# A change to a kernel

A Trainium2 kernel in raw Bass. Each change is traced through the code before it is run; then its result is given, and at the end why.

## The inputs

From the reference program:

~~~python
kernel_name = 'mk_cond_resid_d2_seqx_r4_64bf8c'
~~~

The reference program's inputs, by name, type and shape:

~~~text
x: float32 [16, 256, 512]
cond_2048: float32 [16, 512]
L0_cond_W_emb: float32 [512, 1024]
L0_cond_b_emb: float32 [1024]
L0_cond_g_norm: float32 [512]
L0_cond_W_qkv: float32 [512, 1536]
L0_cond_g_q: float32 [32]
L0_cond_g_k: float32 [32]
L0_cond_W_out: float32 [512, 512]
L1_cond_W_ih: float32 [512, 1536]
L1_cond_W_hh: float32 [512, 1536]
L1_cond_b_ih: float32 [1536]
L1_cond_b_hh: float32 [1536]
~~~

## The kernel

This version passes the check below. Parts that the changes do not touch are left out, as marked.

~~~python
from contextlib import ExitStack
import concourse.bass as bass
from concourse import mybir
F32 = mybir.dt.float32
F32R = mybir.dt.float32r
BF16 = mybir.dt.bfloat16
ALU = mybir.AluOpType
ACT = mybir.ActivationFunctionType
AXX = mybir.AxisListType.X
NB = 16
T = 256
D = 512
NH = 16
DH = 32
KC = 4
ST = 8
NT = T // ST
EPS = 1e-6
ADDR = 16512
class Sem:
    def __init__(self, handle):
        self.h = handle
        self.n = 0
    def up(self, k):
        self.n += k
        return (self, self.n)
class Queues:
    def __init__(self):
        self.q = {}
    def put(self, engine, fn, waits, sem, k):
        tok = sem.up(k) if sem is not None else None
        self.q.setdefault(engine, []).append((list(waits), fn, sem, k))
        return tok
    def emit(self, engine, eng):
        reached = {}
        for waits, fn, sem, k in self.q.get(engine, []):
            for tok in waits:
                if tok is None:
                    continue
# ... lines 40 to 43 left out
            ins = fn(eng)
            if sem is not None:
                ins.then_inc(sem.h, k)
def cond_resid_kernel(nc, x, cond, W_emb, b_emb, g_norm, W_qkv, g_q, g_k, W_out, W_ih, W_hh, b_ih, b_hh, out):
    gscr = nc.dram_tensor("gscr", [NT, 128, 4, 3, 128], F32, kind="Internal").ap()
    xscr = nc.dram_tensor("xscr", [T, NB, D], F32, kind="Internal").ap()
    with ExitStack() as ctx:
        def sem(name):
            return Sem(ctx.enter_context(nc.semaphore(name)))
        Q = Queues()
        def pe(fn, *waits, inc=None):
            return Q.put("pe", fn, waits, inc, 1)
        def dve(fn, *waits, inc=None):
            return Q.put("dve", fn, waits, inc, 1)
        def act(fn, *waits, inc=None):
            return Q.put("act", fn, waits, inc, 1)
        before = [None]
        def pool(fn, *waits, inc):
            before[0] = Q.put("pool", fn, [before[0], *waits], inc, 1)
            return before[0]
        def dma(dst, src, *waits, inc):
            return Q.put("sp", lambda e: e.dma_start(dst, src), waits, inc, 16)
        arena = ctx.enter_context(nc.sbuf_tensor("arena", [128, 207 * 1024 // 4], F32))
        base = [ADDR]
        def sb(name, shape, dt=F32):
            n = 2 if dt == BF16 else 4
            for k in shape[1:]:
                n *= k
            h = nc.alloc_sbuf_tensor_at(name, shape, dt, offset=base[0])
            base[0] += (n + 31) // 32 * 32
            assert base[0] <= ADDR + 207 * 1024, name
            return h[:]
        ident = sb("ident", [128, 128])
        Aff = sb("Aff", [128, KC, NB])
        Shf = sb("Shf", [128, KC, NB])
        condT = sb("condT", [128, KC, NB])
        vT = sb("vT", [128, 14])
        gqs = sb("gqs", [128, 1])
# ... lines 82 to 94 left out
        bsum = sb("bsum", [128, 128], BF16)
        bias = sb("bias", [128, 3 * D])
# ... lines 97 to 99 left out
        a_st = base[0]
        st = [(sb(f"kst{e}", [128, 4, 2, KC, 128], F32R), sb(f"qst{e}", [128, 4, 2, KC, 128], F32R)) for e in range(2)]
        a_kh = base[0]
        kh, kl, qh, ql = (sb(n, [128, 2, KC, 128], F32R) for n in ("kh", "kl", "qh", "ql"))
        a_xf = base[0]
        xf = sb("xf", [128, KC, T])
        a_xh = base[0]
        xh = sb("xh", [128, KC, T], F32R)
        xl = sb("xl", [128, KC, T], F32R)
        a_xb = base[0]
        xb = sb("xb", [128, 2, D])
        raw = sb("raw", [128, 2, D])
        wout = sb("wout", [128, KC, D])
        oT = sb("oT", [128, 2, KC, T])
        xres = sb("xres", [128, 2, D])
        x1s = sb("x1s", [128, 2, D])
        V = sb("V", [128, 2, 2, D])
        sq = sb("sq", [128, 2, D])
        P = sb("P", [128, 2, 4, T])
        PT = sb("PT", [128, 4, 2, 128])
        base[0] = a_st
        wemb = sb("wemb", [128, KC, 2 * D])
        wstage = sb("wstage", [128, KC, 3 * D])
        cnat = sb("cnat", [NB, D])
        vnat = sb("vnat", [14, 128])
        assert base[0] <= a_kh
        base[0] = a_w
        whh = sb("whh", [128, KC, 3 * D])
        wih = sb("wih", [128, KC, 3 * D])
        assert base[0] <= a_st
        GI = sb("GI", [128, 2, ST, 4, 128])
        assert base[0] <= a_st + 2 * 16384
        base[0] = a_kh
        nat = sb("nat", [128, 2, 3 * D])
        x1T = sb("x1T", [128, 2, KC, 128])
        assert base[0] <= a_xf
        x1n = sb("x1n", [128, 2, D])
        assert base[0] <= a_xh
        outG = sb("outG", [128, 2, ST, 128])
        assert base[0] <= a_xb
        hG = sb("hG", [128, 2, 128])
        hT = sb("hT", [128, 128])
        bhn = sb("bhn", [128, 128])
        v_r, v_u, v_v, v_w, v_n, v_z, v_d = (sb(f"v{k}", [128, 128]) for k in range(7))
        assert base[0] <= a_xb + 8192
        bhh = outG.rearrange("p e s f -> p (e s f)")[:, 0:3 * D]
        ps = ctx.enter_context(nc.psum_tensor("ps", [128, 8, 512], F32))
        pS = [ps[:, 2 * e:2 * e + 2, :].rearrange("p a (j t) -> p (a j) t", t=T) for e in range(2)]
        pP = ps[:, 4:6, :].rearrange("p a (j k t) -> p (a j) k t", j=2, k=2)
        pO = [ps[:, 6, 128 * e:128 * e + 128] for e in range(2)]
        pR = [ps[:, 6, 256 + 128 * e:384 + 128 * e] for e in range(2)]
        pM = ps[:, 7, :]
        (s_lc, s_lwe, s_lw, s_lwo, s_x, s_xr, s_id, s_cT, s_cTs, s_ss, s_aff, s_ws, s_wi, s_ssx, s_rx, s_xs, s_xT, s_xn,
         s_xh, s_xlo, s_qkv, s_raw, s_sq, s_red, s_rq, s_nrm, s_qT, s_qTs, s_kTs, s_kst, s_qst, s_v, s_S, s_mx, s_ex, s_ri,
         s_rb, s_P, s_pa, s_pd, s_rT, s_pv, s_o, s_op, s_x1) = (
            sem(n) for n in ("s_lc s_lwe s_lw s_lwo s_x s_xr s_id s_cT s_cTs s_ss s_aff s_ws s_wi s_ssx s_rx s_xs s_xT s_xn "
# ... lines 156 to 158 left out
        xtok = {}
        def x_load(b):
            xtok["x"] = dma(xb, x[b].rearrange("(i p) d -> p i d", p=128), xtok.get("xT"), inc=s_x)
        x_load(0)
        dma(cnat, cond, inc=s_lc)
        dma(vnat[0:8, :], b_emb.rearrange("(c p) -> c p", p=128), inc=s_lc)
        dma(vnat[8:12, :], g_norm.rearrange("(c p) -> c p", p=128), inc=s_lc)
        for j in range(4):
            dma(vnat[12:13, 32 * j:32 * j + 32], g_q.rearrange("(o p) -> o p", o=1), inc=s_lc)
            t_cs = dma(vnat[13:14, 32 * j:32 * j + 32], g_k.rearrange("(o p) -> o p", o=1), inc=s_lc)
        t_we = dma(wemb, W_emb.rearrange("(c p) n -> p c n", p=128), inc=s_lwe)
        t_wl = [dma(wstage[:, :, g * D:(g + 1) * D], W_qkv[:, g * D:(g + 1) * D].rearrange("(c p) n -> p c n", p=128), inc=s)
                for g, s in ((1, s_lw), (0, sem("s_lw0")), (2, sem("s_lw2")))]
        t_wo = dma(wout, W_out.rearrange("(c p) n -> p c n", p=128), inc=s_lwo)
        t_id0 = pool(lambda e: e.memset(ident, 0.0), inc=s_id)
        t_id = pool(lambda e: e.affine_select(out=ident, in_=ident, compare_op=ALU.not_equal, fill=1.0,
                                              base=0, pattern=[[-1, 128]], channel_multiplier=1), t_id0, inc=s_id)
        t_mh = pool(lambda e: e.memset(mh, -0.5), inc=s_id)
        def x_square(b):
            for i in range(2):
                r = sqn[0] % 2
                sqn[0] += 1
                xtok["ssx"] = act(lambda e, i=i, r=r: e.activation(sq[:, r, :], xb[:, i, :], ACT.Square,
                                                                   accum_out=ssx[:, i:i + 1]),
                                  xtok["x"], sqfree.get(r), xtok.get("rx"), inc=s_ssx)
                sqfree[r] = xtok["ssx"]
            t = pool(lambda e: e.tensor_scalar(msx, ssx, 1.0 / D, EPS, ALU.mult, ALU.add),
                     xtok["ssx"], xtok.get("rx"), inc=s_rx)
            xtok["rx"] = pool(lambda e: e.tensor_tensor(rx, msx, mh[:, 0:2], ALU.pow),
                              t, t_mh, xtok.get("xs"), inc=s_rx)
        def x_scale(b):
            for i in range(2):
                xtok["xs"] = dve(lambda e, i=i: e.tensor_scalar(xb[:, i, :], xb[:, i, :], rx[:, i:i + 1], None, ALU.mult),
                                 xtok["rx"], inc=s_xs)
        misc = {"free": []}
        def x_transpose(b, half):
            v = pM.rearrange("p (c t) -> p c t", c=2)
            waits = [xtok["xs"], t_id, *misc["free"]]
            for k in range(2):
                for i in range(2):
                    c = 2 * half + k
                    last = k == 1 and i == 1
                    tok = pe(lambda e, k=k, i=i, c=c: e.transpose(v[:, k, 128 * i:128 * i + 128],
                                                                  xb[:, i, 128 * c:128 * c + 128], ident),
                             *waits, inc=s_xT if last else None)
            if half:
                xtok["xT"] = tok
# ... lines 206 to 217 left out
        sqfree = {}
        rawn = [0]
        rawfree = {}
# ... lines 221 to 223 left out
        stok = {}
        used = {}
        def project(b, i, g):
            waits = [xtok["xn"], t_ws[g], *misc["free"]]
            m = slice(128 * i, 128 * i + 128)
            n = slice(g * D, (g + 1) * D)
            for c in range(KC):
                for k, (xp, wp) in enumerate(((xh, wqh), (xl, wqh), (xh, wql))):
                    tok = pe(lambda e, c=c, k=k, xp=xp, wp=wp: e.matmul(pM, xp[:, c, m], wp[:, c, n],
                                                                        start=(c == 0 and k == 0),
                                                                        stop=(c == KC - 1 and k == 2)),
                             *waits, inc=s_qkv if (c, k) == (KC - 1, 2) else None)
            xtok["qkv"] = tok
            if g == 2:
# ... lines 238 to 257 left out
        def normalize(b, i, g):
            r, t1, t5 = gtok[(b, i, g)]
            rv = raw[:, r, :].rearrange("p (h d) -> p h d", d=DH)
            t6 = dve(lambda e: e.tensor_tensor(rv, rv, rq[:, r, :].unsqueeze(2).to_broadcast([128, NH, DH]), ALU.mult),
                     t1, t5, inc=s_nrm)
            redfree[("n", r)] = t6
            gtok[(b, i, g)] = (r, t6)
        def turn(b, i, g):
            r, t6 = gtok.pop((b, i, g))
            v = pM.rearrange("p (c t) -> p c t", c=KC)
            waits = [t6, t_id, *misc["free"]]
            for c in range(KC):
                tok = pe(lambda e, c=c: e.transpose(v[:, c, :], raw[:, r, 128 * c:128 * c + 128], ident),
                         *waits, inc=s_qT if c == KC - 1 else None)
            rawfree[r] = tok
            if g == 0:
# ... lines 274 to 282 left out
        def stack(b, g):
            for r in range(4):
                src = ((qh, ql)[r // 2], (kh, kl)[r % 2])[g]
                for j in range(4):
                    t = dma(st[b % 2][1 - g][32 * r:32 * r + 32, j].bitcast(F32), src[32 * j:32 * j + 32].bitcast(F32), gtok[("t", g)],
                            used.get(("S", b - 2)), *t_pre, inc=(s_qst, s_kst)[g])
            stok["qk"[g]] = t
            ready.setdefault(b, []).append(t)
        NU = NB * 8
        at = {}
        def unit(U):
            return U // 8, U % 4, (U % 8) // 4
        def a_scores(U):
            b, c, i = unit(U)
            e2 = U % 2
            kst, qst = st[b % 2]
            for j in range(4):
                tok = pe(lambda e, j=j: e.matmul(pS[e2][:, j, :], qst[:, j, i, c, :], kst[:, j, :, c, :],
                                                 start=True, stop=True),
                         *ready[b], at.get(("ex", U - 2)), inc=s_S if j == 3 else None)
            at[("S", U)] = tok
            if U % 8 == 7:
                used[("S", b)] = tok
            at[("mx", U)] = dve(lambda e: e.tensor_reduce(nmx[:, e2, :], pS[e2], AXX, ALU.max, negate=True),
                                tok, at.get(("ex", U - 2)), inc=s_mx)
        def a_exp(U):
            e2 = U % 2
            for j in range(4):
                tok = act(lambda e, j=j: e.activation(P[:, e2, j, :], pS[e2][:, j, :], ACT.Exp, bias=nmx[:, e2, j:j + 1],
                                                      accum_out=rsum[:, e2, j:j + 1]),
                          at[("mx", U)], at.get(("T", U - 2)), at.get(("ri", U - 2)), inc=s_ex if j == 3 else None)
            at[("ex", U)] = tok
            at[("ri", U)] = dve(lambda e: e.reciprocal(rinv[:, e2, :], rsum[:, e2, :]), tok, at.get(("rb", U - 2)), inc=s_ri)
            at[("rb", U)] = dve(lambda e: e.tensor_copy(rB[:, e2, :].rearrange("p (j d) -> p j d", j=4),
                                                        rinv[:, e2, :].unsqueeze(2).to_broadcast([128, 4, DH])),
                                at[("ri", U)], at.get(("rT", U - 2)), inc=s_rb)
        def a_turn(U):
            e2 = U % 2
            for j in range(4):
                for k in range(2):
# ... lines 323 to 330 left out
            at[("pd", U)] = dve(lambda e: e.tensor_copy(PT[:, 2:4, :, :], pP[:, 2:4, :, :]), at[("T", U)],
                                at.get(("pv", U - 1)), inc=s_pd)
            at[("rc", U)] = act(lambda e: e.copy(rTs[:, e2, :], pR[e2]), at[("rT", U)], at.get(("o", U - 2)), inc=s_pa)
        def a_out(U):
            b, c, i = unit(U)
            e2 = U % 2
            for k in range(2):
                for j in range(4):
                    h = 4 * c + j
                    tok = pe(lambda e, j=j, k=k, h=h: e.matmul(pO[e2][32 * j:32 * j + 32, :],
                                                               V[:, b % 2, k, 32 * h:32 * h + 32], PT[:, j, k, :],
                                                               start=(k == 0), stop=(k == 1)),
                             at[("rc", U)], at[("pd", U)], at.get(("o", U - 1)),
                             inc=s_pv if (j, k) == (3, 1) else None)
            at[("pv", U)] = tok
            if U % 8 == 7:
                used[("pv", b)] = tok
            at[("o", U)] = dve(lambda e: e.tensor_tensor(oT[:, b % 2, c, 128 * i:128 * i + 128], pO[e2], rTs[:, e2, :],
                                                         ALU.mult),
                               tok, at[("rc", U)], used.get(("op", b - 2, i)), inc=s_o)
        def r_load(b):
            xtok["r"] = dma(xres, x[b].rearrange("(i p) d -> p i d", p=128), used.get(("x1", b - 1)), inc=s_xr)
        def out_proj(b, i):
            waits = [at[("o", 8 * b + 4 * i + 3)], t_wi, *misc["free"]]
            for c in range(KC):
                tok = pe(lambda e, c=c: e.matmul(pM, oT[:, b % 2, c, 128 * i:128 * i + 128], wout[:, c, :],
                                                 start=(c == 0), stop=(c == KC - 1)),
                         *waits, inc=s_op if c == KC - 1 else None)
            used[("op", b, i)] = tok
            t = dve(lambda e: e.tensor_tensor(x1s[:, i, :], pM, xres[:, i, :], ALU.add), tok, xtok["r"],
                    used.get(("xo", i)), inc=s_x1)
            misc["free"] = [t]
            if i:
                used[("x1", b)] = t
            used[("xo", i)] = dma(xscr[128 * i:128 * i + 128, b, :], x1s[:, i, :], t, inc=s_xo[i])
# ... lines 366 to 424 left out
        def slots(b):
            n, m = b + 1, b + 2
            s = {k: [] for k in range(16)}
            def place(k, f, *a):
                s[k].append(lambda: f(*a))
            if m < NB:
# ... lines 431 to 443 left out
            place(3, r_load, b)
            place(11, out_proj, b, 0)
            if m < NB:
                place(6, x_square, m)
                place(10, x_scale, m)
                place(12, x_transpose, m, 0)
                place(14, x_transpose, m, 1)
            if m == NB:
                place(13, b_load)
            if n == NB:
                place(1, b_clear)
                place(8, b_prepare)
                place(12, first_turn)
                for g in range(3):
                    place(13 + g, first_gate, g)
            return s
        (s_bl, s_bb, s_bz, s_b0, s_bn, s_bias, s_lwh, s_lwi, s_1T, s_1c, s_g, s_gb, s_rn, s_z, s_tr, s_u, s_w, s_n, s_d,
         s_tz, s_h, s_hc, s_og) = (
            sem(n) for n in ("s_bl s_bb s_bz s_b0 s_bn s_bias s_lwh s_lwi s_1T s_1c s_g s_gb s_rn s_z s_tr s_u s_w s_n s_d "
                             "s_tz s_h s_hc s_og").split())
        s_xl, s_st, s_gl, s_out = ([sem(f"{n}{e}") for e in range(2)] for n in ("s_xl", "s_st", "s_gl", "s_out"))
        bt = {}
        t_P = []
        F = [ps[:, 3, :], ps[:, 4, :], ps[:, 5, :]]
        ffree = {}
        gn = [0]
        x_v = xscr.rearrange("(t s) b d -> t (s b) d", s=ST)
        def t_xo(tt):
            i = tt // (NT // 2)
            return (s_xo[i], s_xo[i].n)
        def load_x1(tt):
            bt[("xl", tt)] = dma(x1n[:, tt % 2, :], x_v[tt], t_xo(tt), *bt["E"], bt.get(("1T", tt - 2)), inc=s_xl[tt % 2])
        def f_turn(tt, bank=F[2], free=()):
            v = bank.rearrange("p (c t) -> p c t", c=KC)
            for c in range(KC):
                tok = pe(lambda e, c=c: e.transpose(v[:, c, :], x1n[:, tt % 2, 128 * c:128 * c + 128], ident),
                         bt[("xl", tt)], bt.get(("1c", tt - 1)), *(free or t_P), inc=s_1T if c == KC - 1 else None)
            bt[("1T", tt)] = tok
            bt[("1c", tt)] = act(lambda e: e.copy(x1T[:, tt % 2, :, :], v), tok, bt.get(("gi", tt - 2)), inc=s_1c)
            if 2 <= tt + 2 < NT:
                load_x1(tt + 2)
        def f_gate(tt, g, h, c):
            if (h, c) == (0, 0):
                bt["gb"] = gn[0] % 2
                gn[0] += 1
            k = bt["gb"]
            last = (h, c) == (1, KC - 1)
            n = slice(256 * h, 256 * h + 256)
            tok = pe(lambda e: e.matmul(F[k][:, n], x1T[:, tt % 2, c, :], wih[:, c, g * D + 256 * h:g * D + 256 * h + 256],
                                        start=(c == 0), stop=(c == KC - 1)),
                     bt[("1c", tt)], bt["wi"], *ffree.get(k, t_P), inc=s_g if last else None)
            if last:
                ffree[k] = [store_gate(tt, g, F[k], tok)]
        def store_gate(tt, g, bank, tok):
            t = dve(lambda e: e.tensor_tensor(nat[:, tt % 2, g * D:(g + 1) * D], bank, bias[:, g * D:(g + 1) * D], ALU.add),
                    tok, bt["bias"], bt.get(("st", tt - 2)), inc=s_gb)
            bt[("st", tt)] = dma(gscr[tt, :, :, g, :], nat[:, tt % 2, g * D:(g + 1) * D].rearrange("p (j f) -> p j f", j=4),
                                 t, inc=s_st[tt % 2])
            if g == 2:
                bt[("gi", tt)] = tok
                if ("used", tt - 2) in bt or tt < 2:
                    load_g(tt)
            return t
        def first_turn():
            load_x1(0)
            load_x1(1)
            f_turn(0, pM, misc["free"])
            misc["free"] = [bt[("1c", 0)]]
        def first_gate(g):
            waits = [bt[("1c", 0)], bt["wi"], *misc["free"]]
            for c in range(KC):
                tok = pe(lambda e, c=c: e.matmul(pM, x1T[:, 0, c, :], wih[:, c, g * D:(g + 1) * D],
                                                 start=(c == 0), stop=(c == KC - 1)),
                         *waits, inc=s_g if c == KC - 1 else None)
            misc["free"] = [store_gate(0, g, pM, tok)]
        def load_g(tt):
            v = gscr[tt].rearrange("(s b) j g f -> j b s (g f)", s=ST)
            w = xscr.rearrange("(t s) b (j f) -> t j b s f", s=ST, j=4)
            waits = [bt["gz"], *bt.get(("used", tt - 2), [])]
            for j in range(4):
                dma(GI[32 * j:32 * j + 16, tt % 2, :, 3, :], w[tt, j], t_xo(tt), *waits, inc=s_gl[tt % 2])
            for j in range(4):
                bt[("gl", tt)] = dma(GI[32 * j:32 * j + 16, tt % 2, :, 0:3, :].rearrange("p s g f -> p s (g f)"), v[j],
                                     bt[("st", tt)], *waits, inc=s_gl[tt % 2])
        def b_load():
            t_E = bt["E"] = [stok["k"], stok["q"], xtok["qkv"]]
            dma(bias, b_ih.rearrange("(o n) -> o n", o=1).to_broadcast([128, 3 * D]), inc=s_bl)
            bt["bl"] = dma(bhh, b_hh.rearrange("(o n) -> o n", o=1).to_broadcast([128, 3 * D]), *t_E, inc=s_bl)
            t_bz = pool(lambda e: e.memset(bhn, 0.0), *t_E, inc=s_bz)
            t_hz = pool(lambda e: e.memset(hG, 0.0), inc=s_bz)
            for k in range(3):
                bt["bb"] = dma(bhn[32 * k:32 * k + 4, :], b_hh[2 * D:3 * D].rearrange("(j f) -> j f", j=4), t_bz, inc=s_bb)
            for j in range(4):
                bt["h0"] = dma(hG[32 * j:32 * j + 16, 1, :], cond[:, 128 * j:128 * j + 128], t_hz, inc=s_b0)
            bt["wi"] = dma(wih, W_ih.rearrange("(c p) n -> p c n", p=128), *t_E, inc=s_lwi)
            for j in range(4):
                bt["wh"] = dma(whh[32 * j:32 * j + 32, :, :],
                               W_hh[128 * j:128 * j + 128, :].rearrange("(c f) n -> f c n", c=KC), *t_E, inc=s_lwh)
        def b_clear():
            bt["gz"] = pool(lambda e: e.memset(GI, 0.0), used[("S", NB - 2)], inc=s_bz)
        def b_prepare():
            bt["bias"] = dve(lambda e: e.tensor_tensor(bias[:, 0:2 * D], bias[:, 0:2 * D], bhh[:, 0:2 * D], ALU.add),
                             bt["bl"], inc=s_bias)
            parts = [v_r, v_u, v_v]
            rest = [bhn, v_w, v_n]
            t = bt["bb"]
            for k in range(3):
                pk = parts[k].bitcast(BF16)[:, 0:128]
                t = dve(lambda e, k=k, pk=pk: e.tensor_copy(pk, rest[k]), t, inc=s_bn)
                if k < 2:
                    t = dve(lambda e, k=k, pk=pk: e.tensor_tensor(rest[k + 1], rest[k], pk, ALU.subtract), t, inc=s_bn)
            t = dve(lambda e: e.memset(bsum, 0.0), t, inc=s_bn)
            t2 = dve(lambda e: e.memset(selb, 0.0), t, inc=s_bn)
            for k in range(3):
                pk = parts[k].bitcast(BF16)[:, 0:128]
                q = slice(32 * k, 32 * k + 32)
                dve(lambda e, q=q, pk=pk: e.tensor_copy(bsum[q, :], pk[q, :]), t2, inc=s_bn)
                bt["bn"] = dve(lambda e, q=q, k=k: e.tensor_copy(selb[q, :].rearrange("p (j m) -> p j m", j=4),
                                                                 ident[q, 32 * k:32 * k + 4].unsqueeze(2)
                                                                 .to_broadcast([32, 4, 32])), t2, inc=s_bn)
            bt[("hc", -1, 0)] = bt[("hc", -1, 1)] = dve(lambda e: e.transpose(hT, hG[:, 1, :]), bt["h0"], inc=s_hc)
            bt[("h", -1)] = bt["h0"]
        a_scores(0)
        a_exp(0)
        for U in range(NU):
            b = U // 8
            s = slots(b)
            u = U % 8
            if U + 1 < NU:
                a_scores(U + 1)
            if U:
# ... lines 575 to 577 left out
            a_turn(U)
            if U + 1 < NU:
                a_exp(U + 1)
            for f in s[2 * u + 1]:
                f()
        a_out(NU - 1)
        out_proj(NB - 1, 1)
        t_P[:] = [at[("ex", NU - 1)], at[("pa", NU - 1)], at[("pd", NU - 1)], at[("o", NU - 1)]]
        def inject(t):
            pe(lambda e: e.matmul(ps[:, 0, 0:128], ident, GI[:, (t // ST) % 2, t % ST, 0, :], start=True, stop=False,
                                  skip_group_check=True),
               bt[("gl", t // ST)], bt.get(("v", t - 1)), *(t_P if t == 0 else []))
            pe(lambda e: e.matmul(ps[:, 1, 0:128], ident, GI[:, (t // ST) % 2, t % ST, 1, :], start=True, stop=False,
                                  skip_group_check=True), bt.get(("tz", t - 1)))
            pe(lambda e: e.matmul(ps[:, 0, 128:256], selb, bsum, start=False, stop=False, skip_group_check=True), bt["bn"])
        whg = whh.rearrange("p c (g n) -> p c g n", g=3)
        p_n = ps[:, 0, 128:256]
        def step(t, fill):
            tt, s = t // ST, t % ST
            e2 = tt % 2
            gi = GI[:, e2, s, :, :]
            hp, hn = hG[:, (t + 1) % 2, :], hG[:, t % 2, :]
            for c in range(KC):
                for j in range(4):
                    t_rn = pe(lambda e, c=c, j=j: e.matmul(ps[32 * j:32 * j + 32, 0, 0:256], hT[:, 32 * c:32 * c + 32],
                                                           whg[:, c, 0:3:2, 128 * j:128 * j + 128],
                                                           start=False, stop=(c == KC - 1), skip_group_check=True),
                              bt[("hc", t - 1, c // 2)], bt["wh"], inc=s_rn if (c, j) == (KC - 1, 3) else None)
            for c in range(KC):
                for j in range(4):
                    t_zz = pe(lambda e, c=c, j=j: e.matmul(ps[32 * j:32 * j + 32, 1, 0:128], hT[:, 32 * c:32 * c + 32],
                                                           whg[:, c, 1, 128 * j:128 * j + 128],
                                                           start=False, stop=(c == KC - 1), skip_group_check=True),
                              inc=s_z if (c, j) == (KC - 1, 3) else None)
            bt[("tr", t)] = act(lambda e: e.activation(v_r, ps[:, 0, 0:128], ACT.Tanh, scale=0.5), t_rn, bt.get(("v", t - 1)),
                                inc=s_tr)
            k2 = [slice(64 * k, 64 * k + 64) for k in range(2)]
            tv, tw, tn, td, te, th = ([None] * 2 for _ in range(6))
            for k, q in enumerate(k2):
                tv[k] = dve(lambda e, q=q: e.scalar_tensor_tensor(out=v_v[:, q], in0=v_r[:, q], scalar=1.0, in1=p_n[:, q],
                                                                  op0=ALU.add, op1=ALU.mult), bt[("tr", t)], inc=s_u)
            bt[("v", t)] = tv[1]
            for k, q in enumerate(k2):
                tw[k] = dve(lambda e, q=q: e.scalar_tensor_tensor(out=v_w[:, q], in0=v_v[:, q], scalar=0.5, in1=gi[:, 2, q],
                                                                  op0=ALU.mult, op1=ALU.add), tv[k], bt.get(("n", t - 1)),
                            inc=s_w)
            for k, q in enumerate(k2):
                tn[k] = act(lambda e, q=q: e.activation(v_n[:, q], v_w[:, q], ACT.Tanh), tw[k], bt.get(("h", t - 1)), inc=s_n)
            bt[("n", t)] = tn[1]
            bt[("tz", t)] = act(lambda e: e.activation(v_z, ps[:, 1, 0:128], ACT.Tanh, scale=0.5), t_zz, bt.get(("h", t - 1)),
                                inc=s_tz)
            for k, q in enumerate(k2):
                td[k] = dve(lambda e, q=q: e.tensor_tensor(v_d[:, q], hp[:, q], v_n[:, q], ALU.subtract), tn[k],
                            bt[("h", t - 1)], inc=s_d)
# ... lines 632 to 634 left out
            for k, q in enumerate(k2):
                th[k] = dve(lambda e, q=q: e.scalar_tensor_tensor(out=hn[:, q], in0=v_d[:, q], scalar=0.5, in1=v_n[:, q],
                                                                  op0=ALU.mult, op1=ALU.add), te[k], bt.get(("og", t - 2)),
                            inc=s_h)
            bt[("h", t)] = th[1]
            if t < T - 1:
                for k, q in enumerate(k2):
                    bt[("hc", t, k)] = dve(lambda e, q=q: e.transpose(hT[:, q], hn[:, q]), th[k], t_zz, inc=s_hc)
            for f in fill:
                f()
            bt[("og", t)] = pool(lambda e: e.tensor_tensor(outG[:, e2, s, :], hn, gi[:, 3, :], ALU.add), bt[("h", t)],
                                 bt[("gl", tt)], bt["bias"], bt.get(("out", tt - 2)), inc=s_og)
            if s == ST - 1:
                o_v = out.rearrange("b (t s) (j f) -> t j b s f", s=ST, j=4)
                for j in range(4):
                    bt[("out", tt)] = dma(o_v[tt, j], outG[32 * j:32 * j + 16, e2, :, :], bt[("og", t)], inc=s_out[e2])
                bt[("used", tt)] = [bt[("og", t)], bt[("h", t)]]
                if ("gi", tt + 2) in bt:
                    load_g(tt + 2)
            if t < T - 1:
                inject(t + 1)
        def pieces(tt):
            p = [lambda g=g, h=h, c=c: f_gate(tt, g, h, c) for g in range(3) for h in range(2) for c in range(KC)]
            return [lambda: (f_turn(tt), p[0]())] + p[1:]
# ... lines 659 to 668 left out
        def _(eng):
            Q.emit("sp", eng)
            for z in (*s_out, *s_st, *s_xo):
                eng.wait_ge(z.h, z.n)
        @block.tensor
        def _(eng):
            Q.emit("pe", eng)
        @block.vector
        def _(eng):
            Q.emit("dve", eng)
        @block.scalar
        def _(eng):
            Q.emit("act", eng)
        @block.gpsimd
        def _(eng):
            Q.emit("pool", eng)
_INS = ['x', 'cond_2048', 'L0_cond_W_emb', 'L0_cond_b_emb', 'L0_cond_g_norm', 'L0_cond_W_qkv', 'L0_cond_g_q',
        'L0_cond_g_k', 'L0_cond_W_out', 'L1_cond_W_ih', 'L1_cond_W_hh', 'L1_cond_b_ih', 'L1_cond_b_hh']
_OUTS = [((16, 256, 512), 'float32')]
def kernel(**inputs):
# ... lines 689 to 694 left out
    for name in _INS:
        a = _np.ascontiguousarray(inputs[name])
        arrays[f"in_{name}_dram"] = a
        args.append(nc.dram_tensor(f"in_{name}_dram", a.shape, _mybir.dt.from_np(a.dtype), kind="ExternalInput").ap())
    for i, (shape, dtype) in enumerate(_OUTS):
        dt = _mybir.dt.from_np(_np.dtype(dtype))
        args.append(nc.dram_tensor(f"out_{i}_dram", shape, dt, kind="ExternalOutput").ap())
# ... lines 702 to 706 left out
~~~

## The check

Each version is built for the chip and then run in the instruction-level simulator with its race detector on. The run must end, and the outputs must be finite and agree with the reference within bounds. A version can fail by a data race, a semaphore race, a deadlock, NaN or inf, wrong values, a read of memory that it has not written, or a refusal by the build. The simulator fills memory that was never written with NaN and refuses most reads of bytes that still belong to an earlier tile.

## Change 1, to the kernel above

~~~diff
--- before.py
+++ after.py
@@ -45,7 +45,7 @@
             if sem is not None:
                 ins.then_inc(sem.h, k)
 def cond_resid_kernel(nc, x, cond, W_emb, b_emb, g_norm, W_qkv, g_q, g_k, W_out, W_ih, W_hh, b_ih, b_hh, out):
-    gscr = nc.dram_tensor("gscr", [NT, 128, 4, 3, 128], F32, kind="Internal").ap()
+    gscr = nc.dram_tensor("gscr", [NT, 128, 4, 5, 128], F32, kind="Internal").ap()
     xscr = nc.dram_tensor("xscr", [T, NB, D], F32, kind="Internal").ap()
     with ExitStack() as ctx:
         def sem(name):
@@ -74,6 +74,7 @@
             assert base[0] <= ADDR + 207 * 1024, name
             return h[:]
         ident = sb("ident", [128, 128])
+        identr = sb("identr", [128, 128], F32R)
         Aff = sb("Aff", [128, KC, NB])
         Shf = sb("Shf", [128, KC, NB])
         condT = sb("condT", [128, KC, NB])
@@ -109,12 +110,15 @@
         a_xb = base[0]
         xb = sb("xb", [128, 2, D])
         raw = sb("raw", [128, 2, D])
+        a_wo = base[0]
         wout = sb("wout", [128, KC, D])
         oT = sb("oT", [128, 2, KC, T])
         xres = sb("xres", [128, 2, D])
         x1s = sb("x1s", [128, 2, D])
         V = sb("V", [128, 2, 2, D])
+        a_sq = base[0]
         sq = sb("sq", [128, 2, D])
+        a_P = base[0]
         P = sb("P", [128, 2, 4, T])
         PT = sb("PT", [128, 4, 2, 128])
         base[0] = a_st
@@ -123,26 +127,47 @@
         cnat = sb("cnat", [NB, D])
         vnat = sb("vnat", [14, 128])
         assert base[0] <= a_kh
+        base[0] = a_P
+        bhh = sb("bhh", [128, 3 * D])
+        rest = [sb(f"rest{k}", [128, 128]) for k in range(3)]
+        parts = [sb(f"part{k}", [128, 128], BF16) for k in range(3)]
         base[0] = a_w
         whh = sb("whh", [128, KC, 3 * D])
-        wih = sb("wih", [128, KC, 3 * D])
+        wih_h = sb("wih_h", [128, KC, 3 * D], F32R)
         assert base[0] <= a_st
-        GI = sb("GI", [128, 2, ST, 4, 128])
-        assert base[0] <= a_st + 2 * 16384
+        wst = sb("wst", [128, KC, 3 * D])
+        base[0] = a_st
+        wih_l = sb("wih_l", [128, KC, 3 * D], F32R)
+        x1h, x1l = (sb(n, [128, 2, KC, 128], F32R) for n in ("x1h", "x1l"))
+        a_st1 = a_st + 2 * 16384
+        assert base[0] <= a_st1
+        base[0] = a_st1
+        GI1 = sb("GI1", [128, ST, 6, 128], F32R)
+        outG = sb("outG", [128, 2, ST, 128])
+        assert base[0] <= a_kh
         base[0] = a_kh
-        nat = sb("nat", [128, 2, 3 * D])
-        x1T = sb("x1T", [128, 2, KC, 128])
-        assert base[0] <= a_xf
-        x1n = sb("x1n", [128, 2, D])
-        assert base[0] <= a_xh
-        outG = sb("outG", [128, 2, ST, 128])
-        assert base[0] <= a_xb
+        GI0 = sb("GI0", [128, ST, 6, 128], F32R)
+        a_nat = [base[0], a_wo]
+        nat0 = sb("nat0", [128, 5, D])
+        x1n0 = sb("x1n0", [128, D])
+        assert base[0] <= a_wo
+        base[0] = a_wo
+        nat1 = sb("nat1", [128, 5, D])
+        v_r, v_v, v_w, v_n, v_z, v_d = (sb(f"v{k}", [128, 128]) for k in range(6))
+        assert base[0] <= a_wo + 16384
+        nat = [nat0, nat1]
+        base[0] = a_nat[0]
+        natr0 = sb("natr0", [128, 4, D], F32R)
+        base[0] = a_nat[1]
+        natr1 = sb("natr1", [128, 4, D], F32R)
+        natr = [natr0, natr1]
+        GI = [GI0, GI1]
+        base[0] = a_sq
         hG = sb("hG", [128, 2, 128])
         hT = sb("hT", [128, 128])
-        bhn = sb("bhn", [128, 128])
-        v_r, v_u, v_v, v_w, v_n, v_z, v_d = (sb(f"v{k}", [128, 128]) for k in range(7))
-        assert base[0] <= a_xb + 8192
-        bhh = outG.rearrange("p e s f -> p (e s f)")[:, 0:3 * D]
+        x1n1 = sb("x1n1", [128, D])
+        x1n = [x1n0, x1n1]
+        assert base[0] <= a_P
         ps = ctx.enter_context(nc.psum_tensor("ps", [128, 8, 512], F32))
         pS = [ps[:, 2 * e:2 * e + 2, :].rearrange("p a (j t) -> p (a j) t", t=T) for e in range(2)]
         pP = ps[:, 4:6, :].rearrange("p a (j k t) -> p (a j) k t", j=2, k=2)
@@ -173,6 +198,7 @@
         t_id0 = pool(lambda e: e.memset(ident, 0.0), inc=s_id)
         t_id = pool(lambda e: e.affine_select(out=ident, in_=ident, compare_op=ALU.not_equal, fill=1.0,
                                               base=0, pattern=[[-1, 128]], channel_multiplier=1), t_id0, inc=s_id)
+        t_idr = pool(lambda e: e.tensor_copy(identr, ident), t_id, inc=s_id)
         t_mh = pool(lambda e: e.memset(mh, -0.5), inc=s_id)
         def x_square(b):
             for i in range(2):
@@ -310,7 +336,7 @@
             for j in range(4):
                 tok = act(lambda e, j=j: e.activation(P[:, e2, j, :], pS[e2][:, j, :], ACT.Exp, bias=nmx[:, e2, j:j + 1],
                                                       accum_out=rsum[:, e2, j:j + 1]),
-                          at[("mx", U)], at.get(("T", U - 2)), at.get(("ri", U - 2)), inc=s_ex if j == 3 else None)
+                          at[("mx", U)], at.get(("T", U - 2), bt["bn"]), at.get(("ri", U - 2)), inc=s_ex if j == 3 else None)
             at[("ex", U)] = tok
             at[("ri", U)] = dve(lambda e: e.reciprocal(rinv[:, e2, :], rsum[:, e2, :]), tok, at.get(("rb", U - 2)), inc=s_ri)
             at[("rb", U)] = dve(lambda e: e.tensor_copy(rB[:, e2, :].rearrange("p (j d) -> p j d", j=4),
@@ -451,17 +477,21 @@
             if m == NB:
                 place(13, b_load)
             if n == NB:
-                place(1, b_clear)
-                place(8, b_prepare)
+                place(0, b_weights)
+                place(4, b_first)
+                for g in range(3):
+                    place(5 + 2 * g, b_split, g)
                 place(12, first_turn)
                 for g in range(3):
                     place(13 + g, first_gate, g)
             return s
-        (s_bl, s_bb, s_bz, s_b0, s_bn, s_bias, s_lwh, s_lwi, s_1T, s_1c, s_g, s_gb, s_rn, s_z, s_tr, s_u, s_w, s_n, s_d,
+        (s_bl, s_bb, s_bz, s_b0, s_bn, s_bias, s_lwh, s_1T, s_1c, s_g, s_gb, s_gh, s_gx, s_rn, s_z, s_tr, s_u, s_w, s_n, s_d,
          s_tz, s_h, s_hc, s_og) = (
-            sem(n) for n in ("s_bl s_bb s_bz s_b0 s_bn s_bias s_lwh s_lwi s_1T s_1c s_g s_gb s_rn s_z s_tr s_u s_w s_n s_d "
+            sem(n) for n in ("s_bl s_bb s_bz s_b0 s_bn s_bias s_lwh s_1T s_1c s_g s_gb s_gh s_gx s_rn s_z s_tr s_u s_w s_n s_d "
                              "s_tz s_h s_hc s_og").split())
         s_xl, s_st, s_gl, s_out = ([sem(f"{n}{e}") for e in range(2)] for n in ("s_xl", "s_st", "s_gl", "s_out"))
+        s_lwi = [sem(f"s_lwi{g}") for g in range(3)]
+        s_wsp = sem("s_wsp")
         bt = {}
         t_P = []
         F = [ps[:, 3, :], ps[:, 4, :], ps[:, 5, :]]
@@ -472,14 +502,16 @@
             i = tt // (NT // 2)
             return (s_xo[i], s_xo[i].n)
         def load_x1(tt):
-            bt[("xl", tt)] = dma(x1n[:, tt % 2, :], x_v[tt], t_xo(tt), *bt["E"], bt.get(("1T", tt - 2)), inc=s_xl[tt % 2])
+            bt[("xl", tt)] = dma(x1n[tt % 2], x_v[tt], t_xo(tt), *bt["E"], bt.get(("1T", tt - 2)), inc=s_xl[tt % 2])
         def f_turn(tt, bank=F[2], free=()):
             v = bank.rearrange("p (c t) -> p c t", c=KC)
             for c in range(KC):
-                tok = pe(lambda e, c=c: e.transpose(v[:, c, :], x1n[:, tt % 2, 128 * c:128 * c + 128], ident),
+                tok = pe(lambda e, c=c: e.transpose(v[:, c, :], x1n[tt % 2][:, 128 * c:128 * c + 128], ident),
                          bt[("xl", tt)], bt.get(("1c", tt - 1)), *(free or t_P), inc=s_1T if c == KC - 1 else None)
             bt[("1T", tt)] = tok
-            bt[("1c", tt)] = act(lambda e: e.copy(x1T[:, tt % 2, :, :], v), tok, bt.get(("gi", tt - 2)), inc=s_1c)
+            t = act(lambda e: e.copy(x1h[:, tt % 2, :, :], v), tok, bt["wi"], bt.get(("gi", tt - 2)), inc=s_1c)
+            bt[("1c", tt)] = dve(lambda e: e.tensor_tensor(x1l[:, tt % 2, :, :], v, x1h[:, tt % 2, :, :].bitcast(F32),
+                                                           ALU.subtract), t, bt.get(("gi", tt - 2)), inc=s_1c)
             if 2 <= tt + 2 < NT:
                 load_x1(tt + 2)
         def f_gate(tt, g, h, c):
@@ -489,80 +521,103 @@
             k = bt["gb"]
             last = (h, c) == (1, KC - 1)
             n = slice(256 * h, 256 * h + 256)
-            tok = pe(lambda e: e.matmul(F[k][:, n], x1T[:, tt % 2, c, :], wih[:, c, g * D + 256 * h:g * D + 256 * h + 256],
-                                        start=(c == 0), stop=(c == KC - 1)),
-                     bt[("1c", tt)], bt["wi"], *ffree.get(k, t_P), inc=s_g if last else None)
+            for m, (xp, wp) in enumerate(((x1h, wih_h), (x1l, wih_h), (x1h, wih_l))):
+                tok = pe(lambda e, m=m, xp=xp, wp=wp: e.matmul(F[k][:, n], xp[:, tt % 2, c, :],
+                                                               wp[:, c, g * D + 256 * h:g * D + 256 * h + 256],
+                                                               start=(c == 0 and m == 0), stop=(c == KC - 1 and m == 2)),
+                         bt[("1c", tt)], bt["wl"], *ffree.get(k, t_P), inc=s_g if last and m == 2 else None)
             if last:
                 ffree[k] = [store_gate(tt, g, F[k], tok)]
         def store_gate(tt, g, bank, tok):
-            t = dve(lambda e: e.tensor_tensor(nat[:, tt % 2, g * D:(g + 1) * D], bank, bias[:, g * D:(g + 1) * D], ALU.add),
-                    tok, bt["bias"], bt.get(("st", tt - 2)), inc=s_gb)
-            bt[("st", tt)] = dma(gscr[tt, :, :, g, :], nat[:, tt % 2, g * D:(g + 1) * D].rearrange("p (j f) -> p j f", j=4),
-                                 t, inc=s_st[tt % 2])
+            e2 = tt % 2
+            k = 4 if g == 2 else 2 + g
+            t = t1 = dve(lambda e: e.tensor_tensor(nat[e2][:, k, :], bank, bias[:, g * D:(g + 1) * D], ALU.add),
+                         tok, bt["bias"], bt.get(("st", tt - 2)), inc=s_gb)
+            put = [4]
+            if g < 2:
+                t = act(lambda e: e.copy(natr[e2][:, g, :], nat[e2][:, k, :]), t, bt.get(("st", tt - 2)), inc=s_gh)
+                t = pool(lambda e: e.tensor_tensor(natr[e2][:, k, :], nat[e2][:, k, :], nat[e2][:, g, :], ALU.subtract),
+                         t, inc=s_gx)
+                put = [g, k]
+            for k in put:
+                bt[("st", tt)] = dma(gscr[tt, :, :, k, :], nat[e2][:, k, :].rearrange("p (j f) -> p j f", j=4), t,
+                                     inc=s_st[e2])
             if g == 2:
                 bt[("gi", tt)] = tok
                 if ("used", tt - 2) in bt or tt < 2:
                     load_g(tt)
-            return t
+            return t1
         def first_turn():
             load_x1(0)
             load_x1(1)
             f_turn(0, pM, misc["free"])
             misc["free"] = [bt[("1c", 0)]]
         def first_gate(g):
-            waits = [bt[("1c", 0)], bt["wi"], *misc["free"]]
+            waits = [bt[("1c", 0)], bt["wl"], *misc["free"]]
             for c in range(KC):
-                tok = pe(lambda e, c=c: e.matmul(pM, x1T[:, 0, c, :], wih[:, c, g * D:(g + 1) * D],
-                                                 start=(c == 0), stop=(c == KC - 1)),
-                         *waits, inc=s_g if c == KC - 1 else None)
+                for m, (xp, wp) in enumerate(((x1h, wih_h), (x1l, wih_h), (x1h, wih_l))):
+                    tok = pe(lambda e, c=c, m=m, xp=xp, wp=wp: e.matmul(pM, xp[:, 0, c, :], wp[:, c, g * D:(g + 1) * D],
+                                                                        start=(c == 0 and m == 0),
+                                                                        stop=(c == KC - 1 and m == 2)),
+                             *waits, inc=s_g if (c, m) == (KC - 1, 2) else None)
             misc["free"] = [store_gate(0, g, pM, tok)]
         def load_g(tt):
             v = gscr[tt].rearrange("(s b) j g f -> j b s (g f)", s=ST)
             w = xscr.rearrange("(t s) b (j f) -> t j b s f", s=ST, j=4)
-            waits = [bt["gz"], *bt.get(("used", tt - 2), [])]
+            g = GI[tt % 2].bitcast(F32)
+            waits = [bt[("gz", tt % 2)], *bt.get(("used", tt - 2), [])]
             for j in range(4):
-                dma(GI[32 * j:32 * j + 16, tt % 2, :, 3, :], w[tt, j], t_xo(tt), *waits, inc=s_gl[tt % 2])
+                dma(g[32 * j:32 * j + 16, :, 5, :], w[tt, j], t_xo(tt), *waits, inc=s_gl[tt % 2])
             for j in range(4):
-                bt[("gl", tt)] = dma(GI[32 * j:32 * j + 16, tt % 2, :, 0:3, :].rearrange("p s g f -> p s (g f)"), v[j],
+                bt[("gl", tt)] = dma(g[32 * j:32 * j + 16, :, 0:5, :].rearrange("p s g f -> p s (g f)"), v[j],
                                      bt[("st", tt)], *waits, inc=s_gl[tt % 2])
         def b_load():
-            t_E = bt["E"] = [stok["k"], stok["q"], xtok["qkv"]]
-            dma(bias, b_ih.rearrange("(o n) -> o n", o=1).to_broadcast([128, 3 * D]), inc=s_bl)
-            bt["bl"] = dma(bhh, b_hh.rearrange("(o n) -> o n", o=1).to_broadcast([128, 3 * D]), *t_E, inc=s_bl)
-            t_bz = pool(lambda e: e.memset(bhn, 0.0), *t_E, inc=s_bz)
-            t_hz = pool(lambda e: e.memset(hG, 0.0), inc=s_bz)
-            for k in range(3):
-                bt["bb"] = dma(bhn[32 * k:32 * k + 4, :], b_hh[2 * D:3 * D].rearrange("(j f) -> j f", j=4), t_bz, inc=s_bb)
+            t_E = bt["E"] = [stok["k"], stok["q"], xtok["qkv"], *rawfree.values(), *sqfree.values()]
+            t_hz = pool(lambda e: e.memset(hG, 0.0), *t_E, inc=s_bz)
+            bt[("gz", 0)] = pool(lambda e: e.memset(GI[0].bitcast(F32), 0.0), inc=s_bz)
             for j in range(4):
                 bt["h0"] = dma(hG[32 * j:32 * j + 16, 1, :], cond[:, 128 * j:128 * j + 128], t_hz, inc=s_b0)
-            bt["wi"] = dma(wih, W_ih.rearrange("(c p) n -> p c n", p=128), *t_E, inc=s_lwi)
             for j in range(4):
                 bt["wh"] = dma(whh[32 * j:32 * j + 32, :, :],
                                W_hh[128 * j:128 * j + 128, :].rearrange("(c f) n -> f c n", c=KC), *t_E, inc=s_lwh)
-        def b_clear():
-            bt["gz"] = pool(lambda e: e.memset(GI, 0.0), used[("S", NB - 2)], inc=s_bz)
-        def b_prepare():
+        def b_weights():
+            for g in range(3):
+                n = slice(g * D, (g + 1) * D)
+                bt[("wi", g)] = dma(wst[:, :, n], W_ih[:, n].rearrange("(c p) n -> p c n", p=128), used[("S", NB - 2)],
+                                    inc=s_lwi[g])
+            bt["wi"] = bt[("wi", 2)]
+        def b_split(g):
+            n = slice(g * D, (g + 1) * D)
+            t = act(lambda e: e.copy(wih_h[:, :, n], wst[:, :, n]), bt[("wi", g)], inc=s_wsp)
+            bt["wl"] = dve(lambda e: e.tensor_tensor(wih_l[:, :, n], wst[:, :, n], wih_h[:, :, n].bitcast(F32), ALU.subtract),
+                           t, inc=s_wsp)
+        def b_bias_load():
+            dma(bias, b_ih.rearrange("(o n) -> o n", o=1).to_broadcast([128, 3 * D]), inc=s_bl)
+            bt["bl"] = dma(bhh, b_hh.rearrange("(o n) -> o n", o=1).to_broadcast([128, 3 * D]), inc=s_bl)
+            t_bz = pool(lambda e: e.memset(rest[0], 0.0), inc=s_bz)
+            for k in range(3):
+                bt["bb"] = dma(rest[0][32 * k:32 * k + 4, :], b_hh[2 * D:3 * D].rearrange("(j f) -> j f", j=4), t_bz, inc=s_bb)
+        def b_bias():
             bt["bias"] = dve(lambda e: e.tensor_tensor(bias[:, 0:2 * D], bias[:, 0:2 * D], bhh[:, 0:2 * D], ALU.add),
                              bt["bl"], inc=s_bias)
-            parts = [v_r, v_u, v_v]
-            rest = [bhn, v_w, v_n]
             t = bt["bb"]
             for k in range(3):
-                pk = parts[k].bitcast(BF16)[:, 0:128]
-                t = dve(lambda e, k=k, pk=pk: e.tensor_copy(pk, rest[k]), t, inc=s_bn)
+                t = dve(lambda e, k=k: e.tensor_copy(parts[k], rest[k]), t, inc=s_bn)
                 if k < 2:
-                    t = dve(lambda e, k=k, pk=pk: e.tensor_tensor(rest[k + 1], rest[k], pk, ALU.subtract), t, inc=s_bn)
+                    t = dve(lambda e, k=k: e.tensor_tensor(rest[k + 1], rest[k], parts[k], ALU.subtract), t, inc=s_bn)
             t = dve(lambda e: e.memset(bsum, 0.0), t, inc=s_bn)
             t2 = dve(lambda e: e.memset(selb, 0.0), t, inc=s_bn)
             for k in range(3):
-                pk = parts[k].bitcast(BF16)[:, 0:128]
                 q = slice(32 * k, 32 * k + 32)
-                dve(lambda e, q=q, pk=pk: e.tensor_copy(bsum[q, :], pk[q, :]), t2, inc=s_bn)
+                dve(lambda e, q=q, k=k: e.tensor_copy(bsum[q, :], parts[k][q, :]), t2, inc=s_bn)
                 bt["bn"] = dve(lambda e, q=q, k=k: e.tensor_copy(selb[q, :].rearrange("p (j m) -> p j m", j=4),
                                                                  ident[q, 32 * k:32 * k + 4].unsqueeze(2)
                                                                  .to_broadcast([32, 4, 32])), t2, inc=s_bn)
+        def b_first():
             bt[("hc", -1, 0)] = bt[("hc", -1, 1)] = dve(lambda e: e.transpose(hT, hG[:, 1, :]), bt["h0"], inc=s_hc)
             bt[("h", -1)] = bt["h0"]
+        b_bias_load()
+        b_bias()
         a_scores(0)
         a_exp(0)
         for U in range(NU):
@@ -582,20 +637,24 @@
                 f()
         a_out(NU - 1)
         out_proj(NB - 1, 1)
-        t_P[:] = [at[("ex", NU - 1)], at[("pa", NU - 1)], at[("pd", NU - 1)], at[("o", NU - 1)]]
+        t_P[:] = [at[("ex", NU - 1)], at[("pa", NU - 1)], at[("pd", NU - 1)], at[("o", NU - 1)],
+                  used[("op", NB - 1, 0)], used[("op", NB - 1, 1)], used[("S", NB - 1)], *misc["free"]]
+        bt[("gz", 1)] = pool(lambda e: e.memset(GI[1].bitcast(F32), 0.0), *t_P, inc=s_bz)
         def inject(t):
-            pe(lambda e: e.matmul(ps[:, 0, 0:128], ident, GI[:, (t // ST) % 2, t % ST, 0, :], start=True, stop=False,
-                                  skip_group_check=True),
-               bt[("gl", t // ST)], bt.get(("v", t - 1)), *(t_P if t == 0 else []))
-            pe(lambda e: e.matmul(ps[:, 1, 0:128], ident, GI[:, (t // ST) % 2, t % ST, 1, :], start=True, stop=False,
-                                  skip_group_check=True), bt.get(("tz", t - 1)))
+            for k in range(2):
+                pe(lambda e, k=k: e.matmul(ps[:, 0, 0:128], identr, GI[(t // ST) % 2][:, t % ST, 2 * k, :], start=(k == 0),
+                                           stop=False, skip_group_check=True),
+                   bt[("gl", t // ST)], bt.get(("v", t - 1)), *(t_P if t == 0 else [t_idr]))
             pe(lambda e: e.matmul(ps[:, 0, 128:256], selb, bsum, start=False, stop=False, skip_group_check=True), bt["bn"])
+            for k in range(2):
+                pe(lambda e, k=k: e.matmul(ps[:, 1, 0:128], identr, GI[(t // ST) % 2][:, t % ST, 2 * k + 1, :], start=(k == 0),
+                                           stop=False, skip_group_check=True), bt.get(("tz", t - 1)))
         whg = whh.rearrange("p c (g n) -> p c g n", g=3)
         p_n = ps[:, 0, 128:256]
         def step(t, fill):
             tt, s = t // ST, t % ST
             e2 = tt % 2
-            gi = GI[:, e2, s, :, :]
+            gi = GI[e2].bitcast(F32)[:, s, 4:6, :]
             hp, hn = hG[:, (t + 1) % 2, :], hG[:, t % 2, :]
             for c in range(KC):
                 for j in range(4):
@@ -618,7 +677,7 @@
                                                                   op0=ALU.add, op1=ALU.mult), bt[("tr", t)], inc=s_u)
             bt[("v", t)] = tv[1]
             for k, q in enumerate(k2):
-                tw[k] = dve(lambda e, q=q: e.scalar_tensor_tensor(out=v_w[:, q], in0=v_v[:, q], scalar=0.5, in1=gi[:, 2, q],
+                tw[k] = dve(lambda e, q=q: e.scalar_tensor_tensor(out=v_w[:, q], in0=v_v[:, q], scalar=0.5, in1=gi[:, 0, q],
                                                                   op0=ALU.mult, op1=ALU.add), tv[k], bt.get(("n", t - 1)),
                             inc=s_w)
             for k, q in enumerate(k2):
@@ -642,7 +701,7 @@
                     bt[("hc", t, k)] = dve(lambda e, q=q: e.transpose(hT[:, q], hn[:, q]), th[k], t_zz, inc=s_hc)
             for f in fill:
                 f()
-            bt[("og", t)] = pool(lambda e: e.tensor_tensor(outG[:, e2, s, :], hn, gi[:, 3, :], ALU.add), bt[("h", t)],
+            bt[("og", t)] = pool(lambda e: e.tensor_tensor(outG[:, e2, s, :], hn, gi[:, 1, :], ALU.add), bt[("h", t)],
                                  bt[("gl", tt)], bt["bias"], bt.get(("out", tt - 2)), inc=s_og)
             if s == ST - 1:
                 o_v = out.rearrange("b (t s) (j f) -> t j b s f", s=ST, j=4)
~~~

### Trace

1. Hunks in order.
- `gscr` grows from 3 to 5 gate planes.
- `identr` (F32R) is added; marks `a_wo`, `a_sq`, `a_P` are added.
- New overlays: `bhh`, `rest`, `parts` on `P`; `wih_h` after `whh`; `wst` and `wih_l` at `a_st`, `x1h`/`x1l` behind; `GI1`, `outG` on `st[1]`; `GI0`, `nat0`, `x1n0` from `a_kh`; `nat1`, `v_*` on `wout`/`oT`; `natr` aliases `nat`; `hG`, `hT`, `x1n1` on `sq`.
- Pool copy `identr <- ident` on `s_id`.
- `a_exp` waits `bt["bn"]` for U < 2.
- `slots`: `b_weights` in slot 0, `b_first` in slot 4, `b_split` in slots 5, 7, 9 of the last batch.
- New semaphores `s_gh`, `s_gx`, `s_lwi[0..2]`, `s_wsp`.
- `f_turn`: ACT copy to `x1h`, DVE subtract to `x1l`, both on `s_1c`.
- `f_gate`, `first_gate`: three F32R matmuls per chunk, waiting `bt["wl"]`.
- `store_gate`, `load_g`: hi/lo planes, `GI` of 6 planes.
- `b_load` is split; bias work moves to the start.
- `t_P` is longer; `GI[1]` is cleared after it; `inject` and `step` use new indices.

2. Layout, bytes per partition. Each `kst`/`qst` is 4·2·4·128·4 = 16384, so `st[0]` is `a_st`+0..32768, and `a_kh` = `a_st`+65536. `wst` starts where `wih_h` ends; the assert bounds that by `a_st` without showing equality. If equal, `wst` and `wih_l` (24576 each) coincide and the subtract in `b_split` is in place, element on element. `x1h`+`x1l` = 8192, total 32768 = `a_st1`. `GI1` 24576 + `outG` 8192 = 32768 fills `st[1]` exactly. From `a_kh`: kh..ql 16384, xf/xh/xl 12288, xb 4096, raw 4096, so `a_wo` = +36864. `GI0` 24576 + `nat0` 10240 + `x1n0` 2048 = 36864, which meets the assert. `nat1` 10240 + six `v` 3072 = 13312 ≤ 16384. `hG` 1024 + `hT` 512 + `x1n1` 2048 = 3584 ≤ 4096. `identr` adds 512 bytes to an arena whose total cannot be formed from the printed lines.

3. Bias work moved to the start. `b_bias` now precedes `a_scores(0)`. Its last DVE instruction copies `ident[q, 32 * k:32 * k + 4]` into `selb` and waits only `t2`. `ident` is written by Pool (`t_id0`, `t_id`). Does any wait on the DVE path name `t_id`? The chain starts at `bt["bb"]`, the DMAs into `rest[0]`, which wait `t_bz`. `t_bz` is a `pool(...)` call, and `pool` prepends `before[0]`, so it waits for every earlier Pool instruction in a chain, `t_id` and `t_idr` among them. That closes it. `bhh` 6144 + `rest` 1536 + `parts` 768 = 8448 runs 256 bytes into `PT`. The first `P` write waits `bt["bn"]`; the `PT` copy by DVE is later in the same queue and waits a PE turn that depends on that exp. `bt["bn"]` counts `s_bn`, incremented by DVE alone.

4. `s_wsp`. `b_split` is called for g = 0, 1, 2. The lines:
`t = act(... e.copy(wih_h[:, :, n], wst[:, :, n]), bt[("wi", g)], inc=s_wsp)`
`bt["wl"] = dve(... wih_l[:, :, n], wst[:, :, n], wih_h[:, :, n] ..., t, inc=s_wsp)`
`Sem.up` hands out counts in call order: ACT0 = 1, DVE0 = 2, ACT1 = 3, DVE1 = 4, ACT2 = 5, DVE2 = 6. DVE0 waits ≥ 1, DVE1 ≥ 3, DVE2 ≥ 5, PE ≥ 6. ACT1 names only the DMA `bt[("wi", 1)]`, not DVE0. Can a wait be met by the wrong increments? DVE1 at ≥ 3: DVE contributes at most its one increment, ACT at least two, and ACT's first two are ACT0 and ACT1 if it completes in queue order. DVE2 at ≥ 5 needs all three ACT increments; 6 needs all six. DVE0 at ≥ 1 has only ACT as a source. By count the named waits hold.

5. What remains is whether ACT1's increment is ordered after DVE0's, so that value 2 has one meaning. Between slot 5 and slot 7 of batch 15 lies `a_exp` of a later unit. Slot 5 runs at u = 2 after `a_exp(U + 1)`; at u = 3 `a_scores(U + 1)` puts `at[("mx")]` on DVE behind DVE0, and `a_exp` on ACT waits that token ahead of ACT1 in slot 7. So ACT1 follows a later DVE instruction's completion; the Trainium skill page "PSUM — Partial Sum Buffer" states the DVE and ACT queues are strict FIFO, which is an order of issue. The suspicion weakens but is not closed by a named token.

6. `s_1c` has the same two-engine shape: ACT = 2tt+1, DVE = 2tt+2. ACT(tt) waits `tok`, the transposes, which wait `bt.get(("1c", tt - 1))`, now the DVE token. The increments form one chain, and the ACT and DVE reads of the PSUM bank are serialized by `t`. Bank reuse waits the DVE token, through `misc["free"]` for `pM`.

7. `wih_h` overlays the `a_w` region (weights of `project`). ACT0 waits only the `wst` DMA, which waits `used[("S", NB - 2)]`. The last `project` matmul is issued on PE during batch 14, before slot 13 (`xtok["qkv"]` is taken in `b_load`); the placement is in left-out lines of `slots`. S(14) is issued by `a_scores(119)` at U = 118, u = 6, before slot 13. ACT0 also sits behind exps of batch 15, whose scores wait `ready[15]`, so it follows later PE work.

8. `nat1` and `v_*` on `wout`/`oT`. `wout` is 8192 bytes, so `nat1` covers it and 2048 bytes of `oT[:, 0]`; `v_*` sit at `oT` bytes 2048..5120, reaching into `oT[:, 1]`. Tile tt = 1 writes `nat1` after matmuls that wait `ffree.get(k, t_P)`, and `t_P` now holds both `used[("op", NB - 1, i)]`. `v_r` is written after `t_rn`, which PE issues after `inject(0)` waiting `t_P`. Closed.

9. `GI0`, `nat0`, `x1n0`. The memset waits `t_E` through the Pool chain; `t_E` gains `rawfree` and `sqfree`. `nat0` covers xl's tail, `xb` and half of `raw`; its first write follows `bt[("1c", 0)]`, hence `load_x1(0)` and `bt["E"]`. `x1h` on `qst0` waits `bt["wi"]`, hence S(14).

10. Planes. For g = 0: k = 2, hi to plane 0, remainder in place in plane 2; g = 1 uses 1 and 3; g = 2 uses 4. `inject` reads 0, 2 into bank 0 and 1, 3 into bank 1; `gi[:, 0]` is plane 4, `gi[:, 1]` plane 5. `s_st[e2]` takes five DMAs per tile, waited in full. Bank 0 has one `start=True` before the `selb` matmul overwrites columns 128..255. At t = 0 `identr` is covered via `bt[("gl", 0)]`, `bt[("gz", 0)]` and the Pool chain. Legality: `GI0`/`GI1` are declared F32R, written by memset and DMA through an F32 bitcast, and the Pool subtract writes F32R; on whether the build accepts this, the Trainium skill does not say.

11. Weighing. No fault is certain on every schedule. The riskiest new item is `s_wsp`, incremented by two engines with no token from DVE to the next ACT; the counts of step 4 and the `at[("mx", U)]` wait in `a_exp` close it. Second come the F32R operands written under F32 aliases (`natr`, `GI`) and the arena's extra 512 bytes, which rest on unseen totals and build rules. The forecast is a pass, with a semaphore race or a refusal as the alternatives.

Verdict before the run: it passes the check (chance of passing: 57 in 100).

### Result

The version read memory that it had not written, or went out of bounds.

~~~text
RuntimeError: Attempt to read data for sbuf tensor nat0_114 (id: 72) accessed memory that's potentially conflicting with
  - natr0_123 (line 72, 
~~~

## Trying a fix

The message is cut after `natr0_123 (line 72,`. It names a read through `nat0` of bytes that conflict with `natr0`; 114 and 123 are name suffixes, 72 is also `nat0`'s id. Both tensors are placed at `a_nat[0]`. In `store_gate`, for g < 2, ACT writes plane g through `natr[e2]`, then Pool's subtract reads `nat[e2][:, g, :]`. Pool writes plane k through `natr[e2]`, and the DMA then reads both planes through `nat[e2]`. The waits on `t` order these events, but the reader uses another allocation than the last writer. The added `natr0` and `natr1` set this off. A repair needs one owner for each buffer. Changing only the reads would leave ownership alternating at every tile, so one F32R allocation with an F32 bitcast view, as `GI` has, is better. `nat1` has the same slip and is mended too.

~~~diff
--- before.py
+++ after.py
@@ -148,18 +148,13 @@
         base[0] = a_kh
         GI0 = sb("GI0", [128, ST, 6, 128], F32R)
-        a_nat = [base[0], a_wo]
-        nat0 = sb("nat0", [128, 5, D])
+        nat0 = sb("nat0", [128, 5, D], F32R)
         x1n0 = sb("x1n0", [128, D])
         assert base[0] <= a_wo
         base[0] = a_wo
-        nat1 = sb("nat1", [128, 5, D])
+        nat1 = sb("nat1", [128, 5, D], F32R)
         v_r, v_v, v_w, v_n, v_z, v_d = (sb(f"v{k}", [128, 128]) for k in range(6))
         assert base[0] <= a_wo + 16384
-        nat = [nat0, nat1]
-        base[0] = a_nat[0]
-        natr0 = sb("natr0", [128, 4, D], F32R)
-        base[0] = a_nat[1]
-        natr1 = sb("natr1", [128, 4, D], F32R)
-        natr = [natr0, natr1]
+        natr = [nat0, nat1]
+        nat = [a.bitcast(F32) for a in natr]
         GI = [GI0, GI1]
         base[0] = a_sq
~~~

Every write and read of a gate buffer now names one tensor, so the refused alias is gone for both parities. F32 and F32R have the same size: addresses, the 10240 bytes of each buffer, space asserts and semaphore counts stay. The bitcast view is sliced as `GI`'s already is. The remaining risk is a second fault in the recurrent phase, which the stopped run may not have reached, such as a race over another overlay or wrong values. A pass is more likely than not. Chance of passing: 77 in 100.

The patched version passed the check.

The pass confirms that one allocation per buffer, with a bitcast view, satisfies the check; the patched version was not run on a chip. Addresses, instructions and waits are unchanged, so only the check is quieted, and nothing of the change is given up. "A repair needs one owner for each buffer" is too strong: the message refuses a read, and shows no need beyond a matching name. No run tested the `nat1` hunk alone.

## Why change 1 failed

The rule comes from the check's text and the message: most reads under one tensor's name are refused where another overlapping tensor holds the bytes. Before the change, DVE wrote each gate plane and the DMA read it under the single name `nat`, so the question could not arise.

By the code, the two names share addresses and `t` orders DVE, ACT, Pool and DMA, so a chip would read the intended bytes (not run); only the checker objects.

The trace in hindsight. Step 10 stopped short at "For g = 0: k = 2, hi to plane 0, remainder in place in plane 2". The indices are right, but it took `nat` and `natr` as interchangeable, without asking under which name each plane is written and read. Step 1 had noted "`natr` aliases `nat`"; the two `sb` calls make separate tensors, unlike `GI[0].bitcast(F32)`, a view of one tensor.

Step 11 filed `natr` under "unseen totals and build rules"; the build accepted it, and the deciding lines were printed. Its "No fault is certain on every schedule" is false: `t` fixes the order of the ACT write through `natr` and the Pool read through `nat`. For `natr`, its "written under F32 aliases" fits only the DVE write of planes 2 and 3: ACT and Pool, the last writers of planes 0 to 3, use the F32R name, and the F32 name is on the reads that follow. Step 3 names the wrong copy for the 256 bytes in `PT`: they lie in `PT[:, 0:2]`, while the printed DVE copy writes `PT[:, 2:4]`. The copy that covers them is in left-out lines, so that overlap is not closed by what is printed. Step 8's count holds: `v_*` at `oT` bytes 2048..5120 pass the 4096 bytes of `oT[:, 0]`. Step 9's "xl's tail" is false, though harmless: `GI0` ends at `a_kh`+24576, where `xl` begins, so `nat0` covers all of `xl`. Step 7's "before slot 13" holds, slot 13 running after `a_turn` at u = 6. The top-ranked risk, `s_wsp` with two incrementing engines, stands unchanged in the patched version, as do the F32R `GI` tensors.

To carry over. When a change allocates a second tensor over bytes that a live one still uses, for another dtype or for any other reason, list for each slice the name that last wrote it and the name that reads it; the simulator refuses most reads with a mismatch, whereas a `bitcast` of the writing tensor passed here.
